# A change to a kernel

A Trainium2 kernel in raw Bass. Each change is traced through the code before it is run; then its result is given, and at the end why.

## The inputs

From the reference program:

~~~python
kernel_name = 'mk_gnn_ffn_d1_gnn_r16_3cc95a'
~~~

The reference program's inputs, by name, type and shape:

~~~text
x: float32 [625, 768]
src: int32 [10000]
dst: int32 [10000]
L0_gnn_W1: float32 [768, 768]
L0_gnn_b1: float32 [768]
L0_gnn_W2: float32 [768, 768]
L0_gnn_b2: float32 [768]
L0_ffn_ln1_g: float32 [768]
L0_ffn_ln1_b: float32 [768]
L0_ffn_ln2_g: float32 [768]
L0_ffn_ln2_b: float32 [768]
L0_ffn_Wq: float32 [12, 768, 64]
L0_ffn_Wk: float32 [12, 768, 64]
L0_ffn_Wv: float32 [12, 768, 64]
L0_ffn_Wp: float32 [768, 768]
L0_ffn_bp: float32 [768]
L0_ffn_Wg: float32 [768, 8]
L0_ffn_W1: float32 [8, 768, 3072]
L0_ffn_b1: float32 [8, 3072]
L0_ffn_W2: float32 [8, 3072, 768]
L0_ffn_b2: float32 [8, 768]
~~~

## The kernel

This version passes the check below. Parts that the changes do not touch are left out, as marked.

~~~python
from contextlib import ExitStack
import concourse.bass as bass
from concourse import mybir
F32 = mybir.dt.float32
F32R = mybir.dt.float32r
BF16 = mybir.dt.bfloat16
F16 = mybir.dt.float16
I32 = mybir.dt.int32
U32 = mybir.dt.uint32
ALU = mybir.AluOpType
ACT = mybir.ActivationFunctionType
AX = mybir.AxisListType.X
N, D = 625, 768
NE = 10000
H, HS = 12, 64
E, DF = 8, 3072
EPS = 1e-5
P = 125
C = N // P
HALF = 314
NP = 2 * HALF
DC = D // 128
HB = D // 2
# ... lines 24 to 30 left out
CAP = 128
K_OVER = N // CAP
TILES = E + K_OVER
CH = 3 * D
FCH = DF // (CH // DC)
FW = CH // DC
JW = FW // 128
SCH = 2 * FCH
# ... lines 39 to 45 stand in the diff
RAWS = 4
GNN1, GNN2, WV, WP = range(4)
FRONT = 8
F_SLOTS, F_RAWS = 3, 2
F_SLOT = (0, 1, 2, 0, 1, 2, 0, 1)
# ... lines 51 to 54 left out
PLACE_COL = (0, D, 0, D, 2 * D, 2 * D)
# ... lines 56 to 64 left out
E_SLOT = 2
# ... lines 66 to 70 left out
P1_BANK = (6, 0, 2, 6, 4)
PR = P + 2
ONE_COL = N + 1
DEG_BANK = 5
EARLY_X = 3
# ... lines 76 to 82 stand in the diff
    return ((ah, bh), (ah, bl), (al, bh))
def build(nc, x, src, dst, gW1, gb1, gW2, gb2, ln1_g, ln1_b, ln2_g, ln2_b,
          Wq, Wk, Wv, Wp, bp, Wg, W1, b1, W2, b2, out):
    ctx = ExitStack()
    with ctx:
        def sb(name, shape, dt, stack=ctx):
            return stack.enter_context(nc.sbuf_tensor(name, shape, dt))
        def sem(name):
            return ctx.enter_context(nc.semaphore(name))
# ... lines 92 to 99 left out
        x1_d = nc.dram_tensor("x1_d", (N, D), F32, kind="Internal").ap()
        xf_d = nc.dram_tensor("xf_d", (N, D), F32, kind="Internal").ap()
        hs_d = nc.dram_tensor("hs_d", ((TILES + 1) * CAP, D), F32, kind="Internal").ap()
        ys_d = nc.dram_tensor("ys_d", ((TILES + 1) * CAP, D), F32, kind="Internal").ap()
        ident = sb("ident", [128, 128], F32)
        cmask = sb("cmask", [P, (C - 1) * P + 126], F32)
        before = sb("before", [P, P], BF16)
# ... lines 107 to 111 left out
        lnT = sb("lnT", [128, 4 * DC], F32)
        rows = sb("rows", [4 * DC, 128], F32)
        b1T = sb("b1T", [128, E * DF // 128], F32)
# ... lines 115 to 119 left out
        bc = [sb(f"bc{i}", [128, D], F32) for i in range(2)]
# ... lines 121 to 139 left out
        wtok = sb("wtok", [P, C], F32)
        eidx = sb("eidx", [P, C], I32)
# ... lines 142 to 145 left out
        raw = [sb(f"raw{i}", [128, CH], F32) for i in range(F_RAWS)]
        whi = [sb(f"whi{i}", [128, CH], F32R) for i in range(F_SLOTS - 1)]
        wlo = [sb(f"wlo{i}", [128, CH], F32R) for i in range(F_SLOTS - 1)]
        RW = region("rw", 2 * CH,
                    [("h0", [P, C, D], F32)],
                    [("whi2", [128, CH], F32R), ("wlo2", [128, CH], F32R)],
                    [("k0h", [128, NP], F32R), ("k0l", [128, NP], F32R), ("kgap", [128, 2 * CH - 4 * NP - 16], F32),
                     ("k1h", [128, NP], F32R), ("k1l", [128, NP], F32R)],
                    [("xfb", [P, C, D], F32)])
        h0, xfb = RW["h0"], RW["xfb"]
        whi.append(RW["whi2"])
        wlo.append(RW["wlo2"])
        RB = 7680
        R0 = region("r0", RB,
                    [("xTh", [128, DC, NP], F32R), ("xTl", [128, DC, NP], F32R)],
                    [("h1h", [P, C, D], F32R), ("h1l", [P, C, D], F32R)],
                    [("xf", [P, C, D], F32), ("n1", [P, C, D], F32)],
                    [("qh", [128, PAIRS, NP], F32R), ("ql", [128, PAIRS, NP], F32R)],
                    [("whi3", [128, CH], F32R), ("wlo3", [128, CH], F32R),
                     ("hs", [128, D], F32), ("hgf", [128, DC, CAP], F32),
                     ("hgh", [128, DC, CAP], F32R), ("hgl", [128, DC, CAP], F32R)])
        R1 = region("r1", RB,
                    [("S", [PR, C, NP], I32), ("ohs", [P, EU, NP], BF16), ("ohd", [P, EU, HALF], BF16)],
                    [("h0h", [P, C, D], F32R), ("h0l", [P, C, D], F32R)],
                    [("agh", [128, DC, NP], F32R), ("agl", [128, DC, NP], F32R)],
                    [("hTh", [128, DC, NP], F32R), ("hTl", [128, DC, NP], F32R)],
                    [("raw2", [128, CH], F32), ("raw3", [128, CH], F32),
                     ("hid", [128, 2, FW], F32), ("bia", [128, 2, JW, CAP], F32), ("ysb", [128, D], F32),
                     ("tp", [P, E, E], F32), ("oh0", [P, C, CAP], F32)])
        R2 = region("r2", RB + 608,
# ... lines 176 to 179 left out
                    [("pr", [P, PRS, NP - 2], F32), ("pTh", [P, 2, C, 2 * P], F32R), ("pTl", [P, 2, C, 2 * P], F32R)],
                    [("x2", [P, C, D], F32), ("base", [P, C, D], F32),
                     ("rt", [P, 10, 48], F32), ("iotac", [P, CAP], F32)])
        R3 = region("r3", RB,
                    [("xs", [P, C, D], F32), ("tmp", [P, 2, D], F32),
# ... lines 185 to 192 stand in the diff
        whi += [R0["whi3"]]
        wlo += [R0["wlo3"]]
        whi, wlo = ([t[(n + E_SLOT) % SLOTS] for n in range(SLOTS)] for t in (whi, wlo))
        S, ohs, ohd = R1["S"], R1["ohs"], R1["ohd"]
# ... lines 197 to 205 left out
        hs, hgf, hg = R0["hs"], R0["hgf"], (R0["hgh"], R0["hgl"])
# ... lines 207 to 210 left out
        k_ = [(RW["k0h"], RW["k0l"]), (RW["k1h"], RW["k1l"])]
        x2, base = R2["x2"], R2["base"]
        xs, tmp, b1r = R3["xs"], R3["tmp"], R3["b1r"]
        aff = (R2["aff0"], R2["aff1"])
# ... lines 215 to 224 stand in the diff
        def wide(b, rows_):
            return ps[0:rows_, b:b + 2, 0:HB]
        def halves(t):
            return t.rearrange("p (a b) -> p a b", a=2)
        def blocks(b, rows_, n, width=128):
            flat = ps[0:rows_, b:b + 2, :].rearrange("p a b -> p (a b)")
            return flat[:, 0:n * 128].rearrange("p (n w) -> p n w", w=128)[:, :, 0:width]
        def turned_part(u):
            nb = min(u // 2 % C + 1, 4)
            return ps[0:P, 4 + (u // (2 * C) + u) % 2, 0:512].rearrange("p (n w) -> p n w", w=128)[:, 0:nb, 0:P]
        def pT_part(t, u):
            return t[:, u // 2 % 2, 0:min(u // 2 % C + 1, 4), P * (u % 2):P * (u % 2 + 1)]
        def last_turned(m):
# ... lines 238 to 243 stand in the diff
        def score_rows(u):
            b = score_bank(u)
            if u // 2 % C < 4:
                return ps[0:P, b, :]
# ... lines 248 to 264 left out
        def place(p, tensors):
            return [t[:, PLACE_COL[p]:PLACE_COL[p] + D] for t in tensors[PLACE_SLOT[p]]]
        def raw_unit(j):
            return raw[j % RAW_PLACES // 3][:, j % 3 * D:(j % 3 + 1) * D]
# ... lines 269 to 285 left out
        s_raw = [sem(f"raw_in{i}") for i in range(RAWS)]
# ... lines 287 to 308 left out
        s_tr, s_trh, s_trl, s_pv, s_pvh, s_pvl = (sem(n) for n in (
            "probs_turned", "probs_hi", "probs_lo", "heads_done", "heads_hi", "heads_lo"))
        s_wp, s_x2, s_base, s_n2, s_x2T, s_h2T, s_gate = (sem(n) for n in (
            "attn_projected", "x2_made", "base_made", "n2_made", "x2_turned", "h2T_made", "gates_done"))
# ... lines 313 to 324 stand in the diff
        s_ohe, s_ohT, s_ohl, s_yhalf, s_yh, s_yl, s_sel, s_yin = (sem(n) for n in (
            "last_expert_marked", "marks_turned", "marks_ready", "last_y_half", "last_y_hi", "last_y_lo", "last_y_spread",
            "other_y_added"))
        s_yev, s_yst, s_zt, s_fin, s_out = (sem(n) for n in ("y_read", "y_stored", "zeros_made", "out_made", "out_stored"))
# ... lines 329 to 368 left out
        FULL = [raw_value(FRONT - 2), raw_value(FRONT - 1), 0, 0]
        block = ctx.enter_context(nc.Block())
        @block.sync
        def _(sp):
# ... lines 373 to 378 left out
            def front(n):
                m, half = divmod(n, 2)
                r = raw[n % F_RAWS]
                if m == WV:
                    for c in range(3):
                        sp.dma_start(wview(r)[:, c, :].rearrange("p (h s) -> p h s", h=H),
                                     head(mats[m])[3 * half + c]).then_inc(s_raw[n % F_RAWS], 16)
                else:
                    sp.dma_start(wview(r), mat(mats[m])[:, 3 * half:3 * half + 3, :]
                                 ).then_inc(s_raw[n % F_RAWS], 16)
# ... lines 389 to 404 left out
            def weights(e, t):
                for n in range(SCH):
                    if not isinstance(t, int) or n >= RAWS:
                        sp.wait_ge(s_mlo, SCH * t + n + 1 - RAWS)
# ... lines 409 to 413 left out
                    if n < FCH:
                        sp.dma_start(r[:, :].rearrange("p (c f) -> p c f", c=DC),
                                     W1v[e, :, :, n * FW:(n + 1) * FW]).then_inc(s_raw[n % RAWS], 16)
                    else:
                        sp.dma_start(wview(r), W2v[e, :, JW * (n - FCH):JW * (n - FCH + 1), :]
                                     ).then_inc(s_raw[n % RAWS], 16)
# ... lines 420 to 424 left out
            for c in range(C):
                sp.wait_ge(s_fin, FIN_ORDER.index((c, 1)) + 1)
                r0, r1 = PARTS[0]
                sp.dma_start(tok(out)[r0:r1, c, :], base[r0:r1, c, :]).then_inc(s_out, 16)
            with sp.If(n_over > 0):
# ... lines 430 to 433 left out
                for c in range(C):
                    sp.wait_ge(s_fin2, c + 1)
                    for r0, r1 in PARTS:
                        sp.dma_start(tok(out)[r0:r1, c, :], base[r0:r1, c, :]).then_inc(s_out2, 16)
# ... lines 438 to 440 left out
        def _(g):
            step = Count(g, s_pool)
            gp = nc.gpsimd
            gp.iota(iota16[:, :], pattern=[[1, 626]], base=0, channel_multiplier=0,
                    allow_small_or_imprecise_dtypes=True).then_inc(s_iota, 1)
            step(gp.memset(ident[:, :], 0.0))
            gp.affine_select(out=ident[:, :], in_=ident[:, :], compare_op=ALU.not_equal, fill=1.0,
                             base=0, pattern=[[-1, 128]], channel_multiplier=1).then_inc(s_const, 1)
            gp.memset(onesb[:, :], 1.0).then_inc(s_const, 1)
            step(gp.memset(cmask[:, :], 0.0))
            gp.affine_select(out=cmask[:, (C - 1) * P:], in_=cmask[:, (C - 1) * P:], compare_op=ALU.is_ge, fill=-1e30,
                             base=0, pattern=[[-1, 126]], channel_multiplier=1).then_inc(s_const, 1)
            step(gp.memset(before[:, :], 1.0))
            gp.affine_select(out=before[:, :], in_=before[:, :], compare_op=ALU.is_gt, fill=0.0,
                             base=0, pattern=[[1, P]], channel_multiplier=-1).then_inc(s_const, 1)
            gp.iota(shift8[:, :], pattern=[[-CAP, E]], base=CAP * (E - 1), channel_multiplier=0,
                    allow_small_or_imprecise_dtypes=True).then_inc(s_const, 1)
            step(gp.memset(tri8[:, :, :], float(CAP)))
            gp.affine_select(out=tri8[:, :, :], in_=tri8[:, :, :], compare_op=ALU.is_gt, fill=0.0,
                             base=0, pattern=[[1, E], [-1, E]], channel_multiplier=0).then_inc(s_const, 1)
            gp.iota(iota8[:, :], pattern=[[1, E]], base=0, channel_multiplier=0,
                    allow_small_or_imprecise_dtypes=True).then_inc(s_const, 1)
            gp.iota(capk[:, :], pattern=[[CAP, K_OVER]], base=CAP, channel_multiplier=0,
                    allow_small_or_imprecise_dtypes=True).then_inc(s_const, 1)
            g.wait_ge(s_x, 32)
            for i, a in enumerate((gb1, gb2)):
                g.dma_start(bc[i][:, :], row(a).broadcast_to((128, D))).then_inc(s_bc, 16)
            g.wait_ge(s_bc, 32)
            g.wait_ge(s_xb, C)
            g.dma_start(bc[1][:, :], row(bp).broadcast_to((128, D))).then_inc(s_bp, 16)
            g.wait_ge(s_bp, 16)
            for c in range(C):
                g.wait_ge(s_n1, c + 1)
                gp.tensor_tensor(xf[:, c, :], xf[:, c, :], bc[1][0:P, :], ALU.add).then_inc(s_xfb, 1)
# ... lines 475 to 481 stand in the diff
            for t in range(TILES + 1):
                g.dma_start(hs_d[t * CAP:(t + 1) * CAP, :], bc[0][0:CAP, :]).then_inc(s_zero, 16)
            for t in range(E, TILES + 1):
                g.dma_start(ys_d[t * CAP:(t + 1) * CAP, :], bc[0][0:CAP, :]).then_inc(s_zero, 16)
            g.dma_start(ys_d[0:CAP, :], bc[0][0:CAP, :]).then_inc(s_yst, 16)
# ... lines 487 to 492 left out
            gp.iota(iotac[:, :], pattern=[[1, CAP]], base=0, channel_multiplier=0,
# ... lines 494 to 496 left out
            for r0, r1 in PARTS:
                g.dma_start(base[r0:r1, :, :], tok(x1_d)[r0:r1, :, :]).then_inc(s_x1ld, 16)
            g.wait_ge(s_x1ld, 32)
            for c in range(C):
                g.wait_ge(s_x2, c + 1)
                gp.tensor_tensor(base[:, c, :], base[:, c, :], x2[:, c, :], ALU.add).then_inc(s_base, 1)
# ... lines 503 to 505 left out
            for c in range(C):
                g.indirect_dma_start(out=hs_d[:, :], out_offset=bass.IndirectOffsetOnAxis(ap=slot[:, c:c + 1], axis=0),
                                     in_=n2[:, c, :], in_offset=None).then_inc(s_scat, 16)
            def next_in(t):
                g.wait_ge(s_hgT, t + 1)
                g.dma_start(hs[0:CAP, :], hs_d[bass.ds((t + 1) * CAP, CAP), :]).then_inc(s_hs, 16)
            def y_out(t):
                g.wait_ge(s_yev, 2 * t)
                g.dma_start(ys_d[bass.ds(t * CAP, CAP), :], ysb[0:CAP, :]).then_inc(s_yst, 16)
            def y_back(c, at):
                g.indirect_dma_start(out=x2[:, c, :], out_offset=None, in_=ys_d[:, :],
                                     in_offset=bass.IndirectOffsetOnAxis(ap=at[:, c:c + 1], axis=0)
# ... lines 518 to 527 stand in the diff
            for c in range(C):
                y_back(c, slot1)
            for c in range(C):
                g.wait_ge(s_yg[c], 16)
            n_over = g.value_load(over[0:1, 0:1], min_val=0, max_val=K_OVER)
# ... lines 533 to 544 left out
        def _(a):
            act = nc.scalar
            def hi(out_, in_, s, func=ACT.Copy):
                act.activation(out_, in_, func).then_inc(s, 1)
# ... lines 549 to 553 left out
            def front(n):
                if n >= F_SLOTS:
                    a.wait_ge(*slot_free(n))
                a.wait_ge(s_raw[n % F_RAWS], raw_value(n))
                hi(front_w[F_SLOT[n]][0][:, :], raw[n % F_RAWS][:, :], s_fhi)
            for i, w in enumerate((ln1_g, ln1_b, ln2_g, ln2_b)):
# ... lines 560 to 565 left out
            for c in range(C):
                act.activation(h0[:, c, :], xs[:, c, :], ACT.Identity, accum_out=lsum[:, c:c + 1]).then_inc(s_lsum, 1)
            def centred(c):
                if c >= 2:
                    a.wait_ge(s_xtr, 2 * c - 2)
                act.activation(tmp[:, c % 2, :], xs[:, c, :], ACT.Identity, bias=nmean[:, c:c + 1]).then_inc(s_xc, 1)
# ... lines 572 to 574 left out
            def counts(g):
                a.wait_ge(s_ohused, BOUNDS[g + 1])
                act.activation(cint[g][:, :, :], ps[0:PR, 0:C, 0:HALF], ACT.Copy).then_inc(s_cint, 1)
            def h0_out(c):
                a.wait_ge(s_p1, c + 1)
                act.activation(halves(h0[:, c, :]), wide(P1_BANK[c], P), ACT.Copy).then_inc(s_hev, 1)
# ... lines 581 to 602 left out
            act.activation(lnT[:, :], ps[:, 4, 0:4 * DC], ACT.Copy).then_inc(s_miscev, 1)
            act.activation(b1T[:, :], ps[:, 4, 128:320], ACT.Copy).then_inc(s_miscev, 1)
            a.wait_ge(s_S, 2)
            for c in range(C):
                act.activation(Sd[0][:, c, :], S[:, c, :], ACT.Copy).then_inc(s_Shi, 1)
# ... lines 608 to 611 left out
            for c in range(C):
# ... lines 613 to 615 left out
                act.activation(h0p[0][:, c, :], h0[:, c, :], ACT.Identity, scale=rx[:, 1, c:c + 1]).then_inc(s_h0h, 1)
# ... lines 617 to 625 left out
            def h_turned(c):
# ... lines 627 to 629 left out
                for m in range(DC):
                    act.activation(aff[c % 2][:, m, :], blocks(2 * (c % 2), 128, DC, P)[:, m, :], ACT.Identity,
                                   scale=lnT[:, m:m + 1], bias=lnT[:, DC + m:DC + m + 1]).then_inc(s_aff, 1)
# ... lines 633 to 677 left out
            def wp_hi(k):
# ... lines 679 to 681 left out
                a.wait_ge(s_raw[n], raw_value(2 * WP + n))
                hi(place(p, front_w)[0], raw[n][:, PLACE_COL[p]:PLACE_COL[p] + D], s_fhi)
            def split_hi(n, t):
                if isinstance(t, int) and n < SLOTS:
                    a.wait_ge(*USED[WP])
                else:
                    a.wait_ge(s_used, SCH * t + n + 1 - SLOTS)
                a.wait_ge(s_raw[n % RAWS], (SCH // RAWS * 16) * t + FULL[n % RAWS] + 16 * (n // RAWS + 1))
                hi(whi[n % SLOTS][:, :], raw[n % RAWS][:, :], s_mhi)
            def exponent(u):
                n = score_cols(u)
                a.wait_ge(s_mx, u + 1)
                act.activation(pr[:, u % PRS, 0:n], pr[:, u % PRS, 0:n], ACT.Exp, bias=negmax[:, u % 4, :],
                               scale=-1.0, accum_out=ssum[:, u // 2 % 2, u % 2:u % 2 + 1]).then_inc(s_ex, 1)
            def normed(u):
                n = (u // 2 % C + 1) * P
                a.wait_ge(s_rs, u // 2 + 1)
                act.activation(pr[:, u % PRS, 0:n], pr[:, u % PRS, 0:n], ACT.Copy,
                               scale=rsum[:, u // 2 % 2, u % 2:u % 2 + 1]).then_inc(s_nm[1], 1)
            def turned(u):
# ... lines 702 to 704 left out
                hi(pT_part(pT[0], u), turned_part(u), s_trh)
            def heads_out(t):
                a.wait_ge(s_pv, t + 1)
                for u in (2 * t, 2 * t + 1):
                    hi(heads_home(q[0], u), heads_part(u), s_pvh)
            for i in range(STEPS + 3):
# ... lines 711 to 721 left out
                if 1 <= i <= STEPS and i % C == 0:
                    a.wait_ge(s_tr5, i // C)
                    hi(pT_last(pT[0], i // C - 1), last_turned(i // C - 1), s_trh5)
# ... lines 725 to 732 left out
            def h2_turned(c):
                a.wait_ge(s_x2T, c + 1)
                for m0, m1 in ((0, 4), (4, DC)):
                    act.activation(h2T[:, m0:m1, c * P:(c + 1) * P], blocks(0, 128, DC, P)[:, m0:m1, :], ACT.Copy
                                   ).then_inc(s_h2T, 1)
            for c in range(C):
                if c:
                    h2_turned(c - 1)
# ... lines 741 to 747 stand in the diff
            split_hi(2, 0)
            def tile_part(n_in, part):
                a.wait_ge(s_hgT, n_in)
                for m in part:
                    act.activation(hgf[:, m, :], blocks(6, 128, DC, CAP)[:, m, :], ACT.Identity,
                                   scale=lnT[:, 2 * DC + m:2 * DC + m + 1],
                                   bias=lnT[:, 3 * DC + m:3 * DC + m + 1]).then_inc(s_hga, 1)
# ... lines 755 to 768 stand in the diff
            def y_read(t):
                a.wait_ge(s_used, SCH * t)
                a.wait_ge(s_yst, 16 * t)
                act.activation(ysb[0:CAP, 0:HB], ps[0:CAP, 4, 0:HB], ACT.Copy).then_inc(s_yev, 1)
            def tile(t, first=False):
                for k in range(SCH):
                    if k == 0 and not first:
                        for n in range(AHEAD):
                            split_hi(n, t)
                        y_read(t)
                    if k + AHEAD < SCH and not (first and k == 0):
                        split_hi(k + AHEAD, t)
                    if 1 <= k <= FCH:
                        a.wait_ge(s_used, SCH * t + k)
                        if k >= 3:
                            a.wait_ge(s_hidT, FCH * t + k - 2)
                        act.activation(hid[0:CAP, (k - 1) % 2, :], ps[0:CAP, (k - 1) % 2, 0:FW], ACT.Copy
                                       ).then_inc(s_hidev, 1)
                    if 2 <= k <= FCH + 1:
                        a.wait_ge(s_bia, FCH * t + k - 1)
                        if first and k - 2 == OVER_N2:
                            a.wait_ge(s_scat, 16 * C)
# ... lines 791 to 797 stand in the diff
                    if k == max(TILE_STEPS):
                        tile_hi(DC * t + 2 * DC - EARLY)
# ... lines 800 to 808 stand in the diff
            for c in range(C):
                a.wait_ge(s_fin, FIN_ORDER.index((c, 1)) + 1)
                r0, r1 = PARTS[1]
                a.dma_start(tok(out)[r0:r1, c, :], base[r0:r1, c, :]).then_inc(s_out, 16)
# ... lines 813 to 820 left out
        def _(d):
            dve = nc.vector
            step = Count(d, s_vec)
            def lo(out_, in_, hi_, s, relu=False):
                if relu:
                    dve.scalar_tensor_tensor(out_, in_, 0.0, hi_, ALU.max, ALU.subtract).then_inc(s, 1)
                else:
                    dve.tensor_tensor(out_, in_, hi_, ALU.subtract).then_inc(s, 1)
            def front(n):
                d.wait_ge(s_fhi, n + 1)
                w_hi, w_lo = front_w[F_SLOT[n]]
                lo(w_lo[:, :], raw[n % F_RAWS][:, :], w_hi[:, :], s_flo)
            def front_quarter(i):
# ... lines 834 to 836 left out
                cols = slice(k * CH // 4, (k + 1) * CH // 4)
                ins = dve.tensor_tensor(w_lo[:, cols], raw[n][:, cols], w_hi[:, cols], ALU.subtract)
                if k == 3:
                    ins.then_inc(s_flo, 1)
            def rsqrt(in_, by, op, out_, n, per=None):
# ... lines 842 to 844 left out
                else:
                    dve.tensor_scalar(var[:, 0:n], in_, per, by, ALU.mult, op).then_inc(s_var, 1)
                d.wait_ge(s_root, rsqrts[0])
                step(dve.reciprocal(root[:, 0:n], root[:, 0:n]))
                step(dve.scalar_tensor_tensor(newt[:, 0:n], root[:, 0:n], -0.5, root[:, 0:n], ALU.mult, ALU.mult))
# ... lines 850 to 865 left out
            def onehots(i):
# ... lines 867 to 870 left out
                dve.tensor_scalar(ohd[:, j, :], iota16[:, 0:HALF], ef[:, 3, i:i + 1], ef[:, 2, i:i + 1],
                                  ALU.is_equal, ALU.mult).then_inc(s_oh, 1)
# ... lines 873 to 879 left out
            for i in range(EC):
                onehots(i)
                if i == MEANS_AT:
                    d.wait_ge(s_lsum, C)
                    dve.tensor_scalar(nmean[:, :], lsum[:, :], -1.0 / D, None, ALU.mult).then_inc(s_nmean, 1)
# ... lines 885 to 898 left out
            dve.tensor_copy(last_row[:, :], ident[0:PR, PR - 1:PR + 1]).then_inc(s_ones, 1)
# ... lines 900 to 906 left out
            def x_plus_b2(c):
                dve.tensor_tensor(xs[:, c, :], xs[:, c, :], bc[1][0:P, :], ALU.add).then_inc(s_xb, 1)
# ... lines 909 to 920 left out
            dve.tensor_tensor(rx[:, 1, :], rx[:, 0, :], dinv[:, :], ALU.mult).then_inc(s_dinv, 1)
            d.wait_ge(s_dinv, 1)
            for c in range(C):
# ... lines 924 to 929 left out
                dve.scalar_tensor_tensor(h0p[1][:, c, :], h0[:, c, :], rx[:, 1, c:c + 1], h0p[0][:, c, :],
                                         ALU.mult, ALU.subtract).then_inc(s_h0l, 1)
# ... lines 932 to 934 left out
            for c in range(C):
# ... lines 936 to 938 left out
                dve.scalar_tensor_tensor(tmp[:, c % 2, :].rearrange("p (a b) -> p a b", a=2), wide(2 * (c % 4), P),
                                         dinv[:, c:c + 1], bc[0][0:P, :].rearrange("p (a b) -> p a b", a=2),
                                         ALU.mult, ALU.add).then_inc(s_tb, 1)
# ... lines 942 to 963 left out
            for i in range(C + 1):
                if i < C:
                    d.wait_ge(s_xw, i + 1)
                    dve.scalar_tensor_tensor(xs[:, i, :].rearrange("p (a b) -> p a b", a=2), wide(4 + 2 * (i % 2), P),
                                             dinv[:, i:i + 1], xs[:, i, :].rearrange("p (a b) -> p a b", a=2),
                                             ALU.mult, ALU.add).then_inc(s_x1, 1)
# ... lines 970 to 1030 left out
            def maximum(u):
# ... lines 1032 to 1037 left out
                dve.tensor_tensor_reduce(pr[:, u % PRS, 0:n], score_rows(u)[:, 0:n],
                                         cmask[:, (C - 1 - c) * P:(C - 1 - c) * P + n], -(float(D) ** -0.5), 1e38,
                                         ALU.add, ALU.min, negmax[:, u % 4, :]).then_inc(s_mx, 1)
            def normed(u):
                n = (u // 2 % C + 1) * P
                dve.tensor_scalar(pr[:, u % PRS, 0:n], pr[:, u % PRS, 0:n], rsum[:, u // 2 % 2, u % 2:u % 2 + 1], None,
                                  ALU.mult).then_inc(s_nm[0], 1)
# ... lines 1045 to 1053 left out
            for i in range(STEPS + 3):
# ... lines 1055 to 1070 left out
                if 1 <= i <= STEPS:
# ... lines 1072 to 1074 left out
                    if i % C == 0:
                        d.wait_ge(s_trh5, i // C)
                        lo(pT_last(pT[1], i // C - 1), last_turned(i // C - 1), pT_last(pT[0], i // C - 1), s_trl5)
# ... lines 1078 to 1086 left out
            def split_lo(n, t):
                d.wait_ge(s_mhi, SCH * t + n + 1)
                lo(wlo[n % SLOTS][:, :], raw[n % RAWS][:, :], whi[n % SLOTS][:, :], s_mlo)
            d.wait_ge(s_xfld, 64)
            for c in range(C):
                d.wait_ge(s_wp, c + 1)
                dve.tensor_tensor(x2[:, c, :].rearrange("p (a b) -> p a b", a=2), wide(WP_BANK[c], P),
                                  xfb[:, c, :].rearrange("p (a b) -> p a b", a=2), ALU.add).then_inc(s_x2, 1)
                d.wait_ge(s_x2, c + 1)
                norm(c, n2[:, c, :], x2[:, c, :]).then_inc(s_n2, 1)
            across = lambda v_: v_.rearrange("p (o e) -> p o e", o=1).broadcast_to((P, C, E))
            down = lambda v_: v_.rearrange("p (c o) -> p c o", o=1).broadcast_to((P, C, E))
# ... lines 1099 to 1104 stand in the diff
            ix8 = rt[:, 2, 0:C * E].rearrange("p (c e) -> p c e", e=E).bitcast(U32)
            ohe = rt[:, 3, 0:C * E].rearrange("p (c e) -> p c e", e=E)
            ef5 = rt[:, 6, 8:8 + C]
            step(dve.tensor_tensor(lg, ps[0:P, 2, 0:C * E].rearrange("p (c e) -> p c e", e=E), shift_, ALU.subtract))
            step(dve.tensor_tensor(lg, lg, down(rstd2[:, :]), ALU.mult))
            step(dve.tensor_tensor(lg, lg, across(gbias[:, 0:E]), ALU.add))
# ... lines 1111 to 1116 left out
            dve.tensor_tensor(rt[:, 6, 0:C], mx8[:, :, 0], mx8[:, :, 0], ALU.subtract)
            dve.tensor_copy(eidx[:, :], ix8[:, :, 0])
            step(dve.tensor_copy(ef5, ix8[:, :, 0]))
            ohb = rt[:, 4, 0:C * E // 2].bitcast(BF16).rearrange("p (c e) -> p c e", e=E)
            for to in (ohb, ohe):
                last = dve.tensor_tensor(to, iota8[:, :].rearrange("p (o e) -> p o e", o=1).broadcast_to((P, C, E)),
                                         ef5.rearrange("p (c o) -> p c o", o=1).broadcast_to((P, C, E)), ALU.is_equal)
                last.then_inc(s_oh8, 1)
            d.wait_ge(s_oh8, 2)
# ... lines 1126 to 1132 stand in the diff
            nov = rt[:, 5, 0:E]
            ovend = rt[:, 5, 8:8 + E]
            ovb = rt[:, 5, 16:16 + E]
            rank = rt[:, 5, 24:24 + C]
            own = rt[:, 5, 32:32 + C]
            far = rt[:, 5, 40:40 + C]
            kk = rt[:, 6, 16:16 + C]
            away = rt[:, 6, 24:24 + C]
            home = rt[:, 9, 0:C]
            tk = rt[:, 8, 0:E * K_OVER].rearrange("p (e k) -> p e k", k=K_OVER)
            ok = rt[0:1, 4, 0:E * K_OVER].rearrange("p (s e) -> p s e", e=E)
            prod = rt[:, 0, 0:C * E].rearrange("p (c e) -> p c e", e=E)
            dve.tensor_tensor(tk, cnt.rearrange("p (e o) -> p e o", o=1).broadcast_to((P, E, K_OVER)),
                              capk[:, :].rearrange("p (o k) -> p o k", o=1).broadcast_to((P, E, K_OVER)), ALU.is_gt)
            step(dve.tensor_tensor(prod, rank8, ohe, ALU.mult))
            dve.reduce_sum(nov, tk, AX)
            step(dve.reduce_sum(rank, prod, AX))
            dve.tensor_tensor(tp[:, :, :], tri8[:, :, :],
                              nov.rearrange("p (o e) -> p o e", o=1).broadcast_to((P, E, E)), ALU.mult)
            step(dve.scalar_tensor_tensor(own, ef5, float(CAP), rank, ALU.mult, ALU.add))
            d.wait_ge(s_iotac, 1)
            for c in range(C):
                dve.tensor_scalar(oh0[:, c, :], iotac[:, :], own[:, c:c + 1], None, ALU.is_equal).then_inc(s_oh0, 1)
# ... lines 1156 to 1158 left out
            dve.tensor_tensor(tp[:, 0, :], ovb, shift8[:, :], ALU.add)
            step(dve.scalar_tensor_tensor(ovend, ovb, 1.0 / CAP, nov, ALU.mult, ALU.add))
            step(dve.tensor_tensor(prod, ohe, tp[:, 0:1, :].broadcast_to((P, C, E)), ALU.mult))
            step(dve.reduce_sum(kk, prod, AX))
            step(dve.tensor_tensor(kk, kk, far, ALU.mult))
            step(dve.tensor_tensor(home, own, kk, ALU.add))
            dve.tensor_copy(slot[:, :], home).then_inc(s_slot, 1)
            dve.tensor_scalar(slot1[:, :], home, float(CAP), None, ALU.add)
            step(dve.scalar_tensor_tensor(away, home, float(CAP), far, ALU.add, ALU.mult))
# ... lines 1168 to 1172 left out
            step(dve.reduce_sum(rt[0:1, 6, 32:32 + K_OVER], ok, AX))
            step(dve.tensor_scalar(rt[0:1, 6, 32:32 + K_OVER], rt[0:1, 6, 32:32 + K_OVER], float(E - 1), None, ALU.min))
            dve.tensor_copy(over[0:1, 1:1 + K_OVER], rt[0:1, 6, 32:32 + K_OVER]).then_inc(s_route, 1)
            def tile_in(n_h):
                d.wait_ge(s_hgh, n_h)
                lo(hg[1][:, :, :], hgf[:, :, :], hg[0][:, :, :], s_hgl)
            split_lo(1, 0)
            split_lo(2, 0)
            d.wait_ge(s_eh, 1)
            lo(hg[1][:, 0:EARLY, :], hgf[:, 0:EARLY, :], hg[0][:, 0:EARLY, :], s_el)
            d.wait_ge(s_hgh, 1)
            lo(hg[1][:, EARLY:DC, :], hgf[:, EARLY:DC, :], hg[0][:, EARLY:DC, :], s_hgl)
            for c in range(C):
                dve.tensor_scalar(oh0[:, c, :], iotac[:, :], float(CAP * (E - 1)), home[:, c:c + 1],
                                  ALU.add, ALU.is_equal).then_inc(s_ohe, 1)
            split_lo(3, 0)
            def y_read(t):
                d.wait_ge(s_used, SCH * t)
                d.wait_ge(s_yst, 16 * t)
                dve.tensor_copy(ysb[0:CAP, HB:D], ps[0:CAP, 5, 0:HB]).then_inc(s_yev, 1)
            def tile(e, t, first=False):
                for k in range(SCH):
                    if k == 0 and not first:
                        for n in range(2):
                            split_lo(n, t)
                        y_read(t)
                    if 2 <= k <= FCH + 1:
                        d.wait_ge(s_hidT, FCH * t + k - 1)
                        bcol = b1T[:, bass.ds(e * (DF // 128) + JW * (k - 2), JW)]
                        dve.tensor_tensor(bia[:, k % 2, :, :], blocks(2 + k % 2, 128, JW, CAP),
                                          bcol.rearrange("p (j o) -> p j o", o=1).broadcast_to((128, JW, CAP)),
                                          ALU.add).then_inc(s_bia, 1)
                    if k + 2 < SCH and not (first and k < 2):
                        split_lo(k + 2, t)
                    if 2 <= k <= FCH + 1:
                        d.wait_ge(s_hTh2, FCH * t + k - 1)
# ... lines 1209 to 1233 stand in the diff
                bv = base[:, c, half * HB:(half + 1) * HB]
                dve.scalar_tensor_tensor(bv, ps[0:P, LAST_BANK[c] + half, 0:HB], wtok[:, c:c + 1], bv,
                                         ALU.mult, ALU.add).then_inc(s_fin, 1)
            n_over = d.value_load(over[0:1, 0:1], min_val=0, max_val=K_OVER)
            with d.If(n_over > 0):
                d.wait_ge(s_fin, 2 * C)
                with d.Fori(0, K_OVER) as s:
                    e = d.value_load(over[0:1, bass.ds(s + 1, 1)], min_val=0, max_val=E - 1)
# ... lines 1242 to 1244 left out
                for c in range(C):
                    d.wait_ge(s_yg[c], 32)
                    dve.scalar_tensor_tensor(base[:, c, :], x2[:, c, :], wtok[:, c:c + 1], base[:, c, :],
                                             ALU.mult, ALU.add).then_inc(s_fin2, 1)
        @block.tensor
        def _(pe):
            mm = nc.tensor.matmul
            def wpart(n, c):
                return [wview(t)[:, c % 3, :] for t in front_w[F_SLOT[n + c // 3]]]
            def rows_product(lhs, n, c, bank, ready=None, between=None):
                for m in range(DC):
# ... lines 1256 to 1259 left out
                    for half in range(2):
                        lp = [t[:, m, c * P:(c + 1) * P] for t in lhs]
                        wp = [t[:, half * HB:(half + 1) * HB] for t in wpart(n, m)]
                        for i, (l, rr) in enumerate(pairs(lp, wp)):
                            ins = mm(ps[0:P, bank + half, 0:HB], l, rr,
                                     start=m == 0 and i == 0, stop=m == DC - 1 and i == 2)
                return ins
            def keep_busy(n, left, right, bank=7):
                for _ in range(n):
                    mm(ps[0:left.shape[-1], bank, 0:right.shape[-1]], left, right, start=True, stop=True)
# ... lines 1270 to 1322 left out
            mm(ps[0:1, 0, 0:2], big[:, 0:1], onesb[:, 0:2], start=True, stop=True).then_inc(s_bigs, 1)
# ... lines 1324 to 1548 left out
            fill(TURN_BUSY, 3)
            turn_x2(C - 1)
            gate_products(C - 2)
            fill(GATE_BUSY, 3)
            gate_products(C - 1).then_inc(s_gate, 1)
            keep_busy(RANK_BUSY, held[:, 0:128], held[:, 0:512], 3)
            pe.wait_ge(s_oh8, 1)
            ohb = rt[:, 4, 0:C * E // 2].bitcast(BF16).rearrange("p (c e) -> p c e", e=E)
            for c in range(C):
                for b in range(c + 1):
                    mm(ps[0:P, 3, c * E:(c + 1) * E], before[:, :] if b == c else onesb[:, :], ohb[:, b, :],
                       start=b == 0, stop=b == c)
            for b in range(C):
                ins = mm(ps[0:P, 3, C * E:(C + 1) * E], onesb[:, :], ohb[:, b, :], start=b == 0, stop=b == C - 1)
            ins.then_inc(s_rank, 1)
            def tile_in(came, n_in, n_read):
# ... lines 1565 to 1567 left out
                for m in range(DC):
                    ins = nc.tensor.transpose(blocks(6, 128, DC, CAP)[:, m, :], hs[0:CAP, m * 128:(m + 1) * 128],
                                              ident[0:CAP, 0:CAP])
                ins.then_inc(s_hgT, 1)
            keep_busy(CHOICE_BUSY, held[:, 0:128], held[:, 0:512], 4)
            pe.wait_ge(s_oh0, C)
# ... lines 1574 to 1590 stand in the diff
                def turn_hid(k):
                    pe.wait_ge(s_hidev, FCH * t + k + 1)
                    if not first or k >= 2:
                        pe.wait_ge(s_bia, FCH * t + k - 1)
                    for j in range(JW):
                        ins = nc.tensor.transpose(blocks(2 + k % 2, 128, JW, CAP)[:, j, :],
                                                  hid[0:CAP, k % 2, j * 128:(j + 1) * 128], ident[0:CAP, 0:CAP])
                    ins.then_inc(s_hidT, 1)
                for k in range(FCH):
                    pe.wait_ge(s_mlo, SCH * t + k + 1)
                    if not first or k >= 2:
                        pe.wait_ge(s_hidev, FCH * t + k - 1)
                    i = k % SLOTS
                    for m in range(DC):
                        if first and k == 0 and m == EARLY:
                            pe.wait_ge(s_hgl, 1)
                        wp = [w[i][:, m * FW:(m + 1) * FW] for w in (whi, wlo)]
                        lp = [g_[:, m, :] for g_ in hg]
                        for j, (l, rr) in enumerate(pairs(lp, wp)):
                            ins = mm(ps[0:CAP, k % 2, 0:FW], l, rr, start=m == 0 and j == 0, stop=m == DC - 1 and j == 2)
                    ins.then_inc(s_used, 1)
                    if k:
                        turn_hid(k - 1)
# ... lines 1614 to 1620 stand in the diff
                    pe.wait_ge(s_mlo, SCH * t + FCH + k + 1)
                    pe.wait_ge(s_hTl2, FCH * t + k + 1)
                    i = (FCH + k) % SLOTS
                    for half in range(2):
                        for j in range(JW):
                            wp = [w_[:, j, half * HB:(half + 1) * HB] for w_ in (wview(whi[i]), wview(wlo[i]))]
                            lp = [hTT_part(i2, k)[:, j, :] for i2 in range(2)]
                            for jj, (l, rr) in enumerate(pairs(lp, wp)):
                                ins = mm(ps[0:CAP, 4 + half, 0:HB], l, rr, start=k == 0 and j == 0 and jj == 0,
                                         stop=k == FCH - 1 and j == JW - 1 and jj == 2)
                        if k == FCH - 1 and half == 0:
                            ins.then_inc(s_yhalf, 1)
                    ins.then_inc(s_used, 1)
                    if k == 0:
                        turn_hid(FCH - 1)
                    if k == 1:
                        tile_in(s_hs, 16 * t + 16, t + 1)
# ... lines 1638 to 1657 stand in the diff
            for c in range(3, C):
# ... lines 1659 to 1665 stand in the diff
            with pe.If(n_over > 0):
                pe.wait_ge(s_fin, 2 * C)
                with pe.Fori(0, K_OVER) as s:
                    tile(s + E)
_INS = ["x", "src", "dst", "L0_gnn_W1", "L0_gnn_b1", "L0_gnn_W2", "L0_gnn_b2", "L0_ffn_ln1_g", "L0_ffn_ln1_b",
        "L0_ffn_ln2_g", "L0_ffn_ln2_b", "L0_ffn_Wq", "L0_ffn_Wk", "L0_ffn_Wv", "L0_ffn_Wp", "L0_ffn_bp",
        "L0_ffn_Wg", "L0_ffn_W1", "L0_ffn_b1", "L0_ffn_W2", "L0_ffn_b2"]
def kernel(**inputs):
# ... lines 1674 to 1683 left out
    out = nc.dram_tensor("out_x", (N, D), F32, kind="ExternalOutput").ap()
# ... lines 1685 to 1687 left out
~~~

## The check

Each version is built for the chip and then run in the instruction-level simulator with its race detector on. The run must end, and the outputs must be finite and agree with the reference within bounds. A version can fail by a data race, a semaphore race, a deadlock, NaN or inf, wrong values, a read of memory that it has not written, or a refusal by the build. The simulator fills memory that was never written with NaN and refuses most reads of bytes that still belong to an earlier tile.

## Change 1, to the kernel above

~~~diff
--- before.py
+++ after.py
@@ -39,7 +39,8 @@
 AHEAD = 3
 LAST_BANK = (0, 2, 6, 4, 0)
 FIN_ORDER = ((0, 0), (1, 0), (2, 0), (0, 1), (1, 1), (2, 1), (3, 0), (3, 1), (4, 0), (4, 1))
-Y_BACK_AT = 10
+Y_BACK_AT = 8
+B2_AT = 9
 OVER_N2 = 5
 TILE_STEPS = {FCH + 2: (0, 1), FCH + 3: (2, 3), FCH + 4: (4, 5)}
 SLOTS = 4
@@ -76,7 +77,7 @@
 STEPS = PAIRS * C
 PRS = 5
 SHORT = 2
-TURN_BUSY, GATE_BUSY, RANK_BUSY, CHOICE_BUSY = 3, 3, 8, 12
+TURN_BUSY, GATE_BUSY, RANK_BUSY, CHOICE_BUSY = 3, 3, 8, 9
 EARLY = 4
 def pairs(hi_lo_a, hi_lo_b):
     (ah, al), (bh, bl) = hi_lo_a, hi_lo_b
@@ -185,8 +186,8 @@
                      ("b1r", [96, 2, 128], F32)],
                     [("vh", [P, C, D], F32R), ("vl", [P, C, D], F32R)],
                     [("n2", [P, C, D], F32), ("h2T", [128, DC, NP], F32)],
-                    [("oh7T", [128, C, P], F32R), ("oh8T", [128, C, P], F32R),
-                     ("r3pad", [128, RB - 2 * C * P - 2 * DF // 128 * CAP], F32),
+                    [("oh7T", [128, C, P], F32R),
+                     ("r3pad", [128, RB - C * P - 2 * DF // 128 * CAP], F32),
                      ("hTT", [128, FCH, 2, JW, CAP], F32R)])
         raw += [R1["raw2"], R1["raw3"]]
         front_w = [(whi[i], wlo[i]) for i in range(F_SLOTS)]
@@ -215,10 +216,9 @@
         v = (R3["vh"], R3["vl"])
         n2, h2T = R3["n2"], R3["h2T"]
         rt, tp, iotac, oh0 = R2["rt"], R1["tp"], R2["iotac"], R1["oh0"]
-        oh7T, oh8T, hTT = R3["oh7T"], R3["oh8T"], R3["hTT"]
+        oh7T, hTT = R3["oh7T"], R3["hTT"]
         def hTT_part(i, n):
             return hTT[:, FCH - 1 - n, i, :, :]
-        b2h, b2l = whi[1][0:E, 0:D], wlo[1][0:E, 0:D]
         ps = ctx.enter_context(nc.psum_tensor("ps", [128, 8, 512], F32))
         def two(b, rows_=128):
             return ps[0:rows_, b:b + 2, 0:HALF]
@@ -238,6 +238,8 @@
             return ps[0:P, 4 + m % 2, 0:256].rearrange("p (n w) -> p n w", w=128)[:, :, 0:P]
         def pT_last(t, m):
             return t[:, (C * m + 4) % 2, 4, :].rearrange("p (n w) -> p n w", w=P)
+        def picked(m):
+            return ps[0:128, (6, 7, 5)[m // 2], m % 2 * 128:m % 2 * 128 + CAP]
         def score_bank(u):
             c, r = u // 2 % C, u % 2
             return 2 * r if c == 4 else 2 * (c % 2) + r
@@ -313,12 +315,13 @@
         s_wgs, s_gb, s_gbr = sem("gate_weights_scaled"), sem("gate_bias_done"), sem("gate_bias_read")
         s_slot, s_oh8, s_rank, s_route = sem("rows_chosen"), sem("choice_made"), sem("ranks_done"), sem("routed")
         s_scat = sem("tokens_sent")
-        s_b2in, s_b2h, s_b2l = sem("b2_in"), sem("b2_hi"), sem("b2_lo")
+        s_b2in, s_b2 = sem("b2_rows_in"), sem("b2_rows_added")
         s_pick, s_ea, s_eh, s_el = (sem(n) for n in (
             "first_blocks_picked", "first_blocks_scaled", "first_blocks_hi", "first_blocks_lo"))
         s_iotac, s_oh0, s_hs, s_hgT, s_hga, s_hgh, s_hgl = (sem(n) for n in (
             "slots_numbered", "first_tile_chosen", "tile_in", "tile_turned", "tile_scaled", "tile_hi", "tile_lo"))
         s_used, s_mhi, s_mlo = (sem(n) for n in ("chunks_used", "expert_hi", "expert_lo"))
+        s_mhalf = sem("first_expert_half_hi")
         s_hidev, s_hidT, s_bia, s_hTh2, s_hTl2 = (sem(n) for n in (
             "hid_read", "hid_turned", "hid_biased", "hidT_hi", "hidT_lo"))
         s_yg = [sem(f"y_back{c}") for c in range(C)]
@@ -475,7 +478,6 @@
             g.wait_ge(s_xfb, C)
             for r0, r1 in PARTS:
                 g.dma_start(tok(xf_d)[r0:r1, :, :], xf[r0:r1, :, :]).then_inc(s_xfst, 16)
-            g.dma_start(bc[1][0:E, :], b2[:, :]).then_inc(s_b2in, 16)
             g.wait_ge(s_pj, C + 4)
             gp.memset(bc[0][:, :], 0.0).then_inc(s_zt, 1)
             g.wait_ge(s_zt, 1)
@@ -518,10 +520,15 @@
                                      ).then_inc(s_yg[c], 16)
             g.wait_ge(s_scat, 16 * C)
             next_in(0)
+            g.wait_ge(s_base, C)
+            for c in range(C):
+                g.indirect_dma_start(out=x2[:, c, :], out_offset=None, in_=b2[:, :],
+                                     in_offset=bass.IndirectOffsetOnAxis(ap=eidx[:, c:c + 1], axis=0)
+                                     ).then_inc(s_b2in, 16)
             with g.Fori(1, E) as t:
                 next_in(t)
                 y_out(t)
-            g.wait_ge(s_base, C)
+            g.wait_ge(s_b2, C)
             g.wait_ge(s_route, 1)
             g.wait_ge(s_yst, 16 * E)
             g.wait_ge(s_used, SCH * (E - 1) + Y_BACK_AT)
@@ -741,7 +748,9 @@
                 root_of()
             h2_turned(C - 1)
             a.wait_ge(s_x2, C)
-            split_hi(0, 0)
+            a.wait_ge(s_raw[0], FULL[0] + 16)
+            act.activation(whi[0][:, 0:CH // 2], raw[0][:, 0:CH // 2], ACT.Copy).then_inc(s_mhalf, 1)
+            hi(whi[0][:, CH // 2:CH], raw[0][:, CH // 2:CH], s_mhi)
             a.wait_ge(s_oh8, 1)
             act.activation(rt[:, 7, 0:C], rt[:, 6, 0:C], ACT.Exp).then_inc(s_act, 1)
             split_hi(1, 0)
@@ -755,14 +764,18 @@
             def tile_hi(n_a):
                 a.wait_ge(s_hga, n_a)
                 hi(hg[0][:, :, :], hgf[:, :, :], s_hgh)
-            a.wait_ge(s_pick, 1)
             for m in range(EARLY):
-                act.activation(hgf[:, m, :], blocks(6, 128, DC, CAP)[:, m, :], ACT.Identity,
+                a.wait_ge(s_pick, m // 2 + 1)
+                act.activation(hgf[:, m, :], picked(m), ACT.Identity,
                                scale=lnT[:, 2 * DC + m:2 * DC + m + 1],
                                bias=lnT[:, 3 * DC + m:3 * DC + m + 1]).then_inc(s_ea, 1)
             a.wait_ge(s_ea, EARLY)
             hi(hg[0][:, 0:EARLY, :], hgf[:, 0:EARLY, :], s_eh)
-            tile_part(1, range(EARLY, DC))
+            a.wait_ge(s_hgT, 1)
+            for m in range(EARLY, DC):
+                act.activation(hgf[:, m, :], picked(m), ACT.Identity,
+                               scale=lnT[:, 2 * DC + m:2 * DC + m + 1],
+                               bias=lnT[:, 3 * DC + m:3 * DC + m + 1]).then_inc(s_hga, 1)
             a.wait_ge(s_hga, DC - EARLY)
             hi(hg[0][:, EARLY:DC, :], hgf[:, EARLY:DC, :], s_hgh)
             split_hi(3, 0)
@@ -791,7 +804,6 @@
                         hi(hTT_part(0, k - 2), bia[:, k % 2, :, :], s_hTh2, ACT.Relu)
                     if first and k - 2 == OVER_N2:
                         a.wait_ge(s_ohT, 1)
-                        hi(oh8T[0:E, :, :], blocks(4, E, C, P), s_ohl)
                         hi(oh7T[:, :, :], blocks(6, 128, C, P), s_ohl)
                     if k in TILE_STEPS:
                         tile_part(t + 2, TILE_STEPS[k])
@@ -800,9 +812,6 @@
             tile(0, first=True)
             with a.Fori(1, E) as t:
                 tile(t)
-            a.wait_ge(s_b2in, 16)
-            a.wait_ge(s_used, SCH * (E - 1) + FCH + 6)
-            hi(b2h, bc[1][0:E, :], s_b2h)
             for half in range(2):
                 a.wait_ge(*((s_used, SCH * E) if half else (s_yhalf, E)))
                 hi(whi[0][0:CAP, half * HB:(half + 1) * HB], ps[0:CAP, 4 + half, 0:HB], s_yh)
@@ -1099,6 +1108,8 @@
             shift_ = rt[:, 9, 8:8 + C * E].rearrange("p (c e) -> p c e", e=E)
             d.wait_ge(s_gbr, 1)
             step(dve.tensor_tensor(shift_, down(mv2[:, :, 0]), across(gbias[:, E:2 * E]), ALU.mult))
+            d.wait_ge(s_mhalf, 1)
+            dve.tensor_tensor(wlo[0][:, 0:CH // 2], raw[0][:, 0:CH // 2], whi[0][:, 0:CH // 2], ALU.subtract)
             d.wait_ge(s_gate, 1)
             lg = rt[:, 0, 0:C * E].rearrange("p (c e) -> p c e", e=E)
             mx8 = rt[:, 1, 0:C * E].rearrange("p (c e) -> p c e", e=E)
@@ -1126,7 +1137,8 @@
             d.wait_ge(s_act, 1)
             step(dve.reciprocal(rt[:, 7, 8:8 + C], rt[:, 7, 0:C]))
             dve.tensor_tensor(wtok[:, :], rt[:, 7, 0:C], rt[:, 7, 8:8 + C], ALU.mult)
-            split_lo(0, 0)
+            d.wait_ge(s_mhi, 1)
+            lo(wlo[0][:, CH // 2:CH], raw[0][:, CH // 2:CH], whi[0][:, CH // 2:CH], s_mlo)
             d.wait_ge(s_rank, 1)
             rank8 = ps[0:P, 3, 0:C * E].rearrange("p (c e) -> p c e", e=E)
             cnt = ps[0:P, 3, C * E:C * E + E]
@@ -1209,25 +1221,28 @@
                         if first and k - 2 == OVER_N2:
                             d.wait_ge(s_scat, 16 * C)
                         lo(hTT_part(1, k - 2), bia[:, k % 2, :, :], hTT_part(0, k - 2), s_hTl2, relu=True)
+                    if first and B2_AT <= k < B2_AT + C:
+                        c = k - B2_AT
+                        d.wait_ge(s_b2in, 16 * C)
+                        d.wait_ge(s_base, C)
+                        dve.scalar_tensor_tensor(base[:, c, :], x2[:, c, :], wtok[:, c:c + 1], base[:, c, :],
+                                                 ALU.mult, ALU.add).then_inc(s_b2, 1)
                     if k == max(TILE_STEPS) + 1:
                         tile_in(t + 2)
             tile(0, 0, first=True)
             with d.Fori(1, E) as t:
                 tile(t, t)
-            d.wait_ge(s_b2h, 1)
-            lo(b2l, bc[1][0:E, :], b2h, s_b2l)
-            d.wait_ge(s_base, C)
+            d.wait_ge(s_b2, C)
             def others_y(c):
                 d.wait_ge(s_yg[c], 16)
                 dve.scalar_tensor_tensor(base[:, c, :], x2[:, c, :], wtok[:, c:c + 1], base[:, c, :],
                                          ALU.mult, ALU.add).then_inc(s_yin, 1)
-            for c in range(C - 1):
+            for c in range(C):
                 others_y(c)
             for half in range(2):
                 d.wait_ge(s_yh, half + 1)
                 part = slice(half * HB, (half + 1) * HB)
                 lo(wlo[0][0:CAP, part], ps[0:CAP, 4 + half, 0:HB], whi[0][0:CAP, part], s_yl)
-            others_y(C - 1)
             d.wait_ge(s_yin, C)
             for n, (c, half) in enumerate(FIN_ORDER):
                 d.wait_ge(s_sel, n + 1)
@@ -1574,17 +1589,15 @@
             pe.wait_ge(s_n2, C)
             for m in range(DC):
                 for c in range(C):
-                    ins = mm(blocks(6, 128, DC, CAP)[:, m, :], n2[:, c, m * 128:(m + 1) * 128], oh0[:, c, :],
+                    ins = mm(picked(m), n2[:, c, m * 128:(m + 1) * 128], oh0[:, c, :],
                              start=c == 0, stop=c == C - 1)
-                if m == EARLY - 1:
+                if m % 2 and m < EARLY:
                     ins.then_inc(s_pick, 1)
             ins.then_inc(s_hgT, 1)
             def marks_turned():
                 pe.wait_ge(s_ohe, C)
                 for c in range(C):
-                    nc.tensor.transpose(blocks(6, 128, C, P)[:, c, :], oh0[:, c, :], ident[0:P, 0:P])
-                for c in range(C):
-                    ins = nc.tensor.transpose(blocks(4, E, C, P)[:, c, :], rt[:, 3, c * E:(c + 1) * E], ident[0:P, 0:P])
+                    ins = nc.tensor.transpose(blocks(6, 128, C, P)[:, c, :], oh0[:, c, :], ident[0:P, 0:P])
                 ins.then_inc(s_ohT, 1)
             def tile(t, first=False):
                 pe.wait_ge(*((s_el, 1) if first else (s_hgl, t + 1)))
@@ -1614,7 +1627,7 @@
                     if first and k == 1:
                         marks_turned()
                 if first:
-                    pe.wait_ge(s_ohl, 2)
+                    pe.wait_ge(s_ohl, 1)
                 else:
                     pe.wait_ge(s_yev, 2 * t)
                 for k in range(FCH):
@@ -1638,20 +1651,13 @@
             tile(0, first=True)
             with pe.Fori(1, E) as t:
                 tile(t)
-            def bias_y(c, half):
-                for i, t in enumerate((b2h, b2l)):
-                    mm(ps[0:P, LAST_BANK[c] + half, 0:HB], oh8T[0:E, c, :], t[:, half * HB:(half + 1) * HB],
-                       start=i == 0, stop=False)
             def spread_y(c, half):
                 for i, t in enumerate((whi[0], wlo[0])):
                     ins = mm(ps[0:P, LAST_BANK[c] + half, 0:HB], oh7T[:, c, :], t[0:CAP, half * HB:(half + 1) * HB],
-                             start=False, stop=i == 1)
+                             start=i == 0, stop=i == 1)
                 return ins
-            pe.wait_ge(s_b2l, 1)
             pe.wait_ge(s_hga, DC * (E + 1) - EARLY)
             for half in range(2):
-                for c in range(3):
-                    bias_y(c, half)
                 pe.wait_ge(s_yl, half + 1)
                 for c in range(3):
                     spread_y(c, half).then_inc(s_sel, 1)
@@ -1659,7 +1665,6 @@
                 for half in range(2):
                     if c == C - 1:
                         pe.wait_ge(s_fin, FIN_ORDER.index((0, half)) + 1)
-                    bias_y(c, half)
                     spread_y(c, half).then_inc(s_sel, 1)
             pe.wait_ge(s_route, 1)
             n_over = pe.value_load(over[0:1, 0:1], min_val=0, max_val=K_OVER)
~~~

### Trace

1. The hunks in order:
- Constants: `Y_BACK_AT` 10 to 8, new `B2_AT = 9`, `CHOICE_BUSY` 12 to 9.
- R3: oh8T is dropped and r3pad grows. The names oh8T, b2h and b2l go.
- `picked(m)`: banks 6, 7, 5, two 128-column blocks each.
- Semaphores: s_b2 and s_mhalf are new; s_b2h and s_b2l go.
- Pool: the load of b2 into bc[1] goes. Five gathers of b2 rows by eidx into x2 are added, and a wait on s_b2 before y_back.
- ACT: split of chunk 0 in two halves, picks by pairs, oh8T evacuation and b2 split removed.
- DVE: half of wlo[0] before the gates, half after; base += x2*wtok in tile 0; all others_y before the y split.
- PE: picks into `picked`, marks_turned without the expert marks, s_ohl 2 to 1, bias_y gone, spread_y starts its own group.

2. Sizes. CH = 2304, FW = 384, JW = 3, FCH = 8, SCH = 16, DC = 6, C = 5. R3: oh7T 625, hTT 8*2*3*128 = 6144, r3pad 7680-625-6144 = 911, the sizes sum to 7680. hTT still starts at about 1536, so the parts of it that overlap n2 and h2T are as before. oh7T lies at 0 to 625 over n2. Its write comes after ACT's `a.wait_ge(s_scat, 16 * C)` and `a.wait_ge(s_ohT, 1)`; the latter follows the PE picks that read n2. Closed.

3. Do the picks collide in a bank? m=0,1 go to bank 6 and m=1 increments s_pick to 1; m=2,3 go to bank 7 and m=3 gives 2; m=4,5 go to bank 5 and s_hgT becomes 1. ACT waits `m // 2 + 1`, so it reads bank 6 while PE writes 7, and bank 7 while PE writes 5. Different banks do not collide, as the Trainium skill's PSUM page states. This is cleaner than one bank holding m=0 to 3.

4. Is bank 5 free at the picks? The printed earlier readers are the x2 sums (WP_BANK is left out), and `pe.wait_ge(s_n2, C)` follows them all on DVE. Gates read bank 2, ranks bank 3, h2T banks 0 and 1; keep_busy writes bank 4 from PE itself. Bank 5 is next written by W2 products of tile 0. PE passed `pe.wait_ge(s_hgl, 1)` by then, which follows s_hgh, which follows ACT's s_hga of 2. Ordered.

5. marks_turned: five blocks, four in bank 6 and one in 7. Both were read before s_el. One evacuation now increments s_ohl, and PE waits 1 before the W2 stage, where tile_in overwrites banks 6 and 7. Bank 4 no longer has a reader to protect. The count matches.

6. The ACT half split drops `a.wait_ge(*USED[WP])`. Is whi[0] still in use? After rotation whi[0] is whi2 in RW, over xfb. ACT has waited `a.wait_ge(s_x2, C)`. Each x2 sum follows DVE's `d.wait_ge(s_wp, c + 1)` and reads xfb. So the Wp products and xfb reads are all behind that wait; k0 and k1 are older still. The raw wait FULL[0]+16 equals the old formula for n=0, t=0. What `held` names is left out, though the removed wait was about Wp.

7. DVE's first half has no increment. It reads whi[0] columns 0 to 1151 after s_mhalf = 1. Its next reader is PE after s_mlo 1, which the second half raises. The PSUM page calls the VectorE queue strict FIFO, and many stepped instructions lie between, each waited upon, so the first half is done. The raw[0] refill also waits on s_mlo. s_mhi becomes 1 from the second ACT half, then DVE writes columns 1152 to 2303. The halves cover 2304.

8. Could the early `d.wait_ge(s_mhalf, 1)` deadlock? ACT reaches it after h2_turned(C-1), fed by PE's turn_x2, which needs the x2 and norms that DVE has already issued. The raw[0] load depends on front units being spent, and DVE's part of those is earlier. The gate products need s_h2T, which ACT raised before. No cycle is visible.

9. b2 gathers. Who writes eidx? `dve.tensor_copy(eidx[:, :], ix8[:, :, 0])`, before slot's copy with s_slot. Pool's scatter waits are left out at 503 to 505, but the scatter reads slot, and Pool waits `s_scat` at 80 first. eidx is I32, values 0 to 7, and b2 has E rows of D, as the old load `b2[:, :]` into `bc[1][0:E, :]` shows.

10. The gathers overwrite x2. Readers: DVE norm (before the gates), PE turn_x2 (before s_gate, which DVE waited before slot), Pool's base add, closed by the moved `g.wait_ge(s_base, C)`. All are ordered.

11. DVE in tile 0: k = 9, 10, ..., 13 gives c = 0 to 4, within 16 trips. It waits s_b2in for the full 80, so five transfers sharing one semaphore are harmless; the DMA page warns only of partial counts. Pool issues them after next_in(0), which needs only s_hgT 1, raised before tile 0. No cycle. Each raises s_b2, reaching 5.

12. y_back also writes x2: it follows `g.wait_ge(s_b2, C)`. Does 8 in place of 10 remove a guard? The wait becomes s_used 120. The data guard is s_yst 16*E = 128: one zero fill plus seven y_out stores. x2 lies in R2, away from the weight slots. So the constant is timing only.

13. others_y over base: DVE waits s_b2 at C, then all five s_yg before the y split. PE waits s_yl, but Pool's y_back needs s_b2, s_used 120, s_yst and s_route, none behind s_yl. No deadlock.

14. spread_y: `start=i == 0` on each bank (0, 2, 6, then 4, 0, plus half), one group per bank, 384 columns. Removed s_b2l ordered readers of banks 0 to 3; now s_yl 1 follows DVE's tile reads and, through s_yh, ACT's. Banks 6 and 7: s_hga = 2 + 8*6 = 50 equals 9*6-4. Banks 4 and 5 are written for c=3 after both s_yl. Bank 0 for c=4 waits s_fin 1 and bank 1 waits 4.

15. whi[0] is overwritten after s_yhalf E; its last chunk, n=12, is used at k=4 of stage two, before k=7. Removing ACT's s_used 126 wait exposes nothing, since b2h is gone.

16. Value: previously base += wtok*(b2 + y) for marked rows; now base += wtok*b2[eidx] for every row, then wtok*y. The sum is the same, and b2 is unsplit fp32.

17. Forecast: no fault is found. The riskiest new access is the gather into x2, where `g.wait_ge(s_base, C)` closes Pool's base add. The left-out lines, such as WP_BANK and `held`, leave a little doubt. The version should pass.

Verdict before the run: it passes the check (chance of passing: 87 in 100).

### Result

The version passed the check. It also gave the right result on a Trainium2 chip.

## Why change 1 passed

A near version failed with a data race:

~~~text
PsumBankConflict: PSUM bank conflict (core 0): Activation READ(ps) and the earlier PE WRITE(ps) both use PSUM bank 6, partitions 0-31, and nothing orders them: the earlier instruction is PE instruction #2642 and engine Activation is only synchronized with PE instructions through #2632.
Prior Instruction I-7424 :  PE Matmult out=[dt.float32@ps_set+3328:[[4096, 128], [1, 128]]] in=[dt.float32@oh0_set+512:[[640, 125], [1, 128]], dt.float32@n2_set+3328:[[3840, 125], [1, 128]]] start_tensor_calc=False stop_tensor_calc=True tile_size=(128, 128) tile_position=(0, 0)  update:S[first_blocks_picked]++1
[cut]
~~~

From that version to this one:

~~~diff
--- before.py
+++ after.py
@@ -79,5 +79,5 @@
 SHORT = 2
 TURN_BUSY, GATE_BUSY, RANK_BUSY, CHOICE_BUSY = 3, 3, 8, 9
-EARLY = 3
+EARLY = 4
 def pairs(hi_lo_a, hi_lo_b):
     (ah, al), (bh, bl) = hi_lo_a, hi_lo_b
@@ -239,4 +239,6 @@
         def pT_last(t, m):
             return t[:, (C * m + 4) % 2, 4, :].rearrange("p (n w) -> p n w", w=P)
+        def picked(m):
+            return ps[0:128, (6, 7, 5)[m // 2], m % 2 * 128:m % 2 * 128 + CAP]
         def score_bank(u):
             c, r = u // 2 % C, u % 2
@@ -764,18 +766,15 @@
                 hi(hg[0][:, :, :], hgf[:, :, :], s_hgh)
             for m in range(EARLY):
-                a.wait_ge(s_pick, m + 1)
-                act.activation(hgf[:, m, :], blocks(6, 128, DC, CAP)[:, m, :], ACT.Identity,
+                a.wait_ge(s_pick, m // 2 + 1)
+                act.activation(hgf[:, m, :], picked(m), ACT.Identity,
                                scale=lnT[:, 2 * DC + m:2 * DC + m + 1],
                                bias=lnT[:, 3 * DC + m:3 * DC + m + 1]).then_inc(s_ea, 1)
             a.wait_ge(s_ea, EARLY)
             hi(hg[0][:, 0:EARLY, :], hgf[:, 0:EARLY, :], s_eh)
+            a.wait_ge(s_hgT, 1)
             for m in range(EARLY, DC):
-                if m < DC - 1:
-                    a.wait_ge(s_pick, m + 1)
-                    act.activation(hgf[:, m, :], blocks(6, 128, DC, CAP)[:, m, :], ACT.Identity,
-                                   scale=lnT[:, 2 * DC + m:2 * DC + m + 1],
-                                   bias=lnT[:, 3 * DC + m:3 * DC + m + 1]).then_inc(s_hga, 1)
-                else:
-                    tile_part(1, (m,))
+                act.activation(hgf[:, m, :], picked(m), ACT.Identity,
+                               scale=lnT[:, 2 * DC + m:2 * DC + m + 1],
+                               bias=lnT[:, 3 * DC + m:3 * DC + m + 1]).then_inc(s_hga, 1)
             a.wait_ge(s_hga, DC - EARLY)
             hi(hg[0][:, EARLY:DC, :], hgf[:, EARLY:DC, :], s_hgh)
@@ -1591,7 +1590,7 @@
             for m in range(DC):
                 for c in range(C):
-                    ins = mm(blocks(6, 128, DC, CAP)[:, m, :], n2[:, c, m * 128:(m + 1) * 128], oh0[:, c, :],
+                    ins = mm(picked(m), n2[:, c, m * 128:(m + 1) * 128], oh0[:, c, :],
                              start=c == 0, stop=c == C - 1)
-                if m < DC - 1:
+                if m % 2 and m < EARLY:
                     ins.then_inc(s_pick, 1)
             ins.then_inc(s_hgT, 1)
~~~

The easiest place to break is the early read of the picks: Activation reads some picked PSUM blocks, to write `hgf`, while PE is still writing others. The kernel is safe because `picked(m)` puts each pair in its own bank, `(6, 7, 5)[m // 2]`. Its semaphore rises only after the odd block (`if m % 2 and m < EARLY`), and the reader waits `a.wait_ge(s_pick, m // 2 + 1)`. So each bank's ten products end before its first read, and the last pair waits on `s_hgT`.

The near version used `blocks(6, 128, DC, CAP)`, which puts four blocks in bank 6, with one increment per block. The message's write at ps_set+3328 is bank 6 (3072) plus 256, the block m=2, and its n2 offset agrees (4*768+256). Five products per block put PE #2632 at the end of m=0. Activation, synchronized only that far, was therefore likely reading block m=0.

The rule is in the PSUM page and the message: two engines' accesses to one bank and quadrant must be ordered, even at different columns. The page says the chip raises PSUM_COLLISION; no chip run of the near version is shown. `EARLY = 4` makes the early blocks whole pairs.

The trace in hindsight. The forecast was right. Step 3 decided it: banks 6, 7 and 5, and a wait of `m // 2 + 1`, recount correctly. Step 16 is false in "for marked rows": the removed `bias_y` used marks turned from `rt[:, 3, ...]`, the `ohe` of every token, so every row already received b2, and the sum stays the same. Recounted and true: R3's sizes summing to 7680, s_used 120, s_yst 128, s_hga 50, chunk 12 as the last user of whi[0]. Step 4 is false where it calls the x2 sums the printed earlier readers of bank 5: the printed reads of `turned_part` and `last_turned` use that bank too. They are ordered as well, since PE waits on `s_oh0`, which DVE raises after `d.wait_ge(s_act, 1)`, and Activation raises `s_act` after those reads. Steps 4 and 6 rested partly on left-out lines (`WP_BANK`, `held`). The pass settles the open doubts about the early split of whi[0] and the gather into x2 for the simulator, and the chip run gave the right result.

To carry over. When a change lets one engine read parts of a PSUM result before the whole is written, check that each early semaphore value covers every product still due in the bank being read, not only the columns read.
